# A change to a kernel

A Trainium2 kernel in raw Bass. Each change is traced through the code before it is run; then its result is given, and at the end why.

## The inputs

From the reference program:

~~~python
kernel_name = 'mk_gnn_preln_d2_gnn_r64_2fb2da'
~~~

The reference program's inputs, by name, type and shape:

~~~text
x: float32 [50000, 64]
src: int32 [25000]
dst: int32 [25000]
edge_attr_64: float32 [25000, 64]
L0_gnn_Ws: float32 [4, 64, 256]
L0_gnn_attn_l: float32 [4, 4, 64]
L0_gnn_attn_r: float32 [4, 4, 64]
L0_gnn_gat_bias: float32 [4, 256]
L0_gnn_h_bias: float32 [64]
L1_gnn_W_full: float32 [192, 128]
L1_gnn_b_full: float32 [128]
L1_gnn_bn1_g: float32 [128]
L1_gnn_bn1_b: float32 [128]
L1_gnn_bn2_g: float32 [64]
L1_gnn_bn2_b: float32 [64]
~~~

## The kernel

This version passes the check below. Parts that the changes do not touch are left out, as marked.

~~~python
from contextlib import ExitStack
import concourse.bass as bass
from concourse import mybir
ALU = mybir.AluOpType
ACT = mybir.ActivationFunctionType
F32 = mybir.dt.float32
I32 = mybir.dt.int32
U8 = mybir.dt.uint8
BF16 = mybir.dt.bfloat16
AX_X = mybir.AxisListType.X
P = 128
D = 64
H = 4
L = 4
ROW = D + H
EDGE_W = D + 2 * H
HALF = 98
TILES = 2 * HALF
TPG = 4
GE = TPG * P
G = TILES // TPG
EP = TILES * P
# ... lines 23 to 36 left out
def at(k, back=0):
    return k + (AHEAD + 1 - back)
def pipelined(eng, stages, down=False, lead=4, slots=2):
    for i in range(G + lead):
        for lag, fn in stages:
            k = i - lag
            if 0 <= k < G:
                fn(k, G - 1 - k if down else k, k % slots, k // slots)
# ... lines 45 to 50 left out
def inner(a, shape):
    return a.unsqueeze(len(a.shape)).broadcast_to(shape)
def build(nc, x, src, dst, edge_attr, Ws, attn_l, attn_r, gat_bias, h_bias, W_full, b_full,
          bn1_g, bn1_b, bn2_g, bn2_b, out):
    N = x.shape[0]
    E = src.shape[0]
    LAST_P = (N - (G - 1) * GN) // NODE_T
    LAST_E = E - (G - 1) * GE
    LAST_P2 = (N - (2 * G - 1) * GN2) // NODE_T2
    assert (2 * G - 1) * GN2 + LAST_P2 * NODE_T2 == N and 0 < LAST_P2 <= P
    assert (G - 1) * GN + LAST_P * NODE_T == N and 0 < LAST_P <= P
    assert TILES == CH * CT and E < EP and 0 < LAST_E
    PAD_DST = N + 1
    dram = lambda name, shape, dt=F32: nc.dram_tensor(name, shape, dt).ap()
    src_pad = dram("src_pad", [EP], I32)
    dst_pad = dram("dst_pad", [1 + EP + P], I32)
# ... lines 67 to 72 stand in the diff
        return stack.enter_context(nc.sbuf_tensor(name, shape, dt))
    signals = []
    def sem(stack, name):
        signals.append(nc.alloc_semaphore(name=name))
        return signals[-1]
# ... lines 78 to 85 left out
        for signal in signals:
# ... lines 87 to 89 left out
    with top:
        wide = mem(top, "wide", [P, EP + 1])
        edge = mem(top, "edge", [P, TILES, ROW])
        row_of_x1 = mem(top, "row_of_x1", [P, TILES], I32)
        scatter_row = mem(top, "scatter_row", [P, TILES], I32)
        ident = mem(top, "ident", [P, P])
        ones = mem(top, "ones", [P, P])
        eps = mem(top, "eps", [P, 1])
        w_heads = mem(top, "w_heads", [P, L, 2, D])
        w_row = mem(top, "w_row", [P, L, ROW])
        w_edge = mem(top, "w_edge", [D, L, EDGE_W])
        w_edge_full = mem(top, "w_edge_full", [P, L, EDGE_W])
        w_edge0 = mem(top, "w_edge0", [P, 2 * H])
        w_chain = mem(top, "w_chain", [D, L - 1, ROW])
        w_node = mem(top, "w_node", [D + 1, D])
        const_h = mem(top, "const_h", [D, L + 1])
# ... lines 106 to 112 stand in the diff
        row_of_source = mem(layer_mem, "row_of_source", [P, TILES], I32)
        gates = mem(layer_mem, "gates", [Q, 2, CE + 1], BF16)
        reach = mem(layer_mem, "reach", [Q, 2, 2, CE], BF16)
        carry_in = mem(layer_mem, "carry_in", [1, 4, Q])
        first_mem = ExitStack()
        src_row = mem(first_mem, "src_row", [P, TILES], I32)
        dst_row = mem(first_mem, "dst_row", [P, TILES], I32)
        src_f = mem(first_mem, "src_f", [P, TILES])
        tiles_before = mem(first_mem, "tiles_before", [P, TILES])
        not_above = mem(first_mem, "not_above", [P, TILES])
        equal_to = mem(first_mem, "equal_to", [P, TILES])
# ... lines 124 to 126 left out
        bank = [banks[:, n] for n in range(8)]
# ... lines 128 to 139 left out
        with ExitStack() as st:
# ... lines 141 to 161 left out
            dst_f = mem(st, "dst_f", [P, TILES])
            last_f = mem(st, "last_f", [P, TILES])
            tmp_f = mem(st, "tmp_f", [P, TILES])
# ... lines 165 to 167 left out
            rows_loaded = sem(st, "rows_loaded")
            weights_loaded = sem(st, "weights_loaded")
            keep_stored = sem(st, "keep_stored")
            dve_step = sem(st, "dve_step")
# ... lines 172 to 178 stand in the diff
                pool.memset(pad_i[:, 0:128], 0).then_inc(consts_set, 1)
                pool.memset(pad_i[:, 128:256], PAD_DST).then_inc(consts_set, 1)
                pool.memset(pad_i[:, 256:384], PAD_DST + 1).then_inc(consts_set, 1)
# ... lines 182 to 188 left out
                pool.memset(ident[:], 0.0).then_inc(consts_set, 1)
# ... lines 190 to 196 left out
            def _(sp):
# ... lines 198 to 207 left out
                sp.dma_start(ahead_i[0:HALF], half(dst_pad[1 + P:1 + P + EP])).then_inc(rows_loaded, 16)
                sp.dma_start(ahead_i[HALF:HALF + 1, 0], one_row(dst_pad[1:1 + P])).then_inc(rows_loaded, 16)
                sp.dma_start(rows_i[HALF:HALF + 1, 2, 0, 0:1], pad_i[0:1, 448:449]).then_inc(rows_loaded, 16)
                for r in (0, D):
                    for l in range(L):
                        sp.dma_start(w_raw[r:r + D, l].rearrange("p h o -> p (h o)"), Ws[l]).then_inc(weights_loaded, 16)
                    for h in range(H):
                        for_h = gat_bias[:, h * D:(h + 1) * D].rearrange("l f -> f l")
                        with nc.allow_non_contiguous_dma(reason="a few biases"):
                            sp.dma_start(bias_raw[r:r + D, :, h], for_h).then_inc(weights_loaded, 16)
                    sp.dma_start(hb[r:r + D], one_col(h_bias)).then_inc(weights_loaded, 16)
                for n, a in enumerate((attn_l, attn_r)):
# ... lines 220 to 226 stand in the diff
                    sp.dma_start(bn_cols[0:D, 3 + n:4 + n], one_col(a)).then_inc(weights_loaded, 16)
                sp.wait_ge(dve_step, KEEP_READY)
                sp.dma_start(half(keep_row[0:EP]), keep_u[:]).then_inc(keep_stored, 16)
                sp.dma_start(one_row(keep_row[EP:EP + 1]), last_keep[0:1, 0:1]).then_inc(keep_stored, 16)
                sp.wait_ge(keep_stored, 32)
            @block.vector
            def _(v):
                count = [0]
                def link(ins):
                    count[0] += 1
                    ins.then_inc(dve_step, 1)
                    v.wait_ge(dve_step, count[0])
                v.wait_ge(rows_loaded, 7 * 16)
                link(v.tensor_copy(rows_f, rows_i[:]))
                assert count[0] == ROWS_CONVERTED
                link(v.tensor_tensor(keep_u[:], rows_f[0:HALF, 1], rows_f[0:HALF, 2], ALU.is_equal))
                assert count[0] == KEEP_READY
                link(v.tensor_copy(ahead_f[:], ahead_i[:]))
# ... lines 245 to 265 left out
                v.wait_ge(weights_loaded, WEIGHT_LOADS * 16)
# ... lines 267 to 287 left out
                v.tensor_copy(chain_t[:, 0], ident[0:D, 0:D]).then_inc(dve_step, 1)
                v.memset(const_h[:, 0:1], 0.0).then_inc(dve_step, 1)
                count[0] += 10
                v.wait_ge(dve_step, count[0])
# ... lines 292 to 338 left out
        with ExitStack() as st:
            SLOTS = 4
            uses = [(G - s + SLOTS - 1) // SLOTS for s in range(SLOTS)]
            norm = mem(st, "norm", [P, 2, TPG, 2, D])
# ... lines 343 to 345 left out
            stat = mem(st, "stat", [P, 2, 4, TPG, 2])
            logs = mem(st, "logs", [P, TPG * 2])
            sources = mem(st, "sources", [HALF, GE], I32)
            reached = mem(st, "reached", [HALF + 1, 2, GE], BF16)
# ... lines 350 to 355 stand in the diff
                wide_ready, edges_in_psum, rows_ready, logits_ready = [
                    sem(st, f"e_{name}") for name in (
                        "summed", "mean", "centered", "squared", "summed2", "logged", "rstd", "normed", "subtracted",
                        "norm_in_psum", "norm_t_ready", "wide_ready", "edges_in_psum", "rows_ready", "logits_ready")]
# ... lines 360 to 365 left out
            sp_paced = sem(st, "sp_paced")
# ... lines 367 to 369 left out
            def _(pool):
                for k in range(X_SLOTS, G):
                    before = k - X_SLOTS
                    pool.wait_ge(centered, at(before))
# ... lines 374 to 376 left out
            def _(sp):
                def load(k, g, s, turn):
                    sp.wait_ge(reached_ready, at(k, back=1))
                    sp.sem_inc(sp_paced, 1)
                    sp.dma_start(sources[:], lanes(src_pad[bass.ds(k * GE, GE)], HALF)).then_inc(sources_in, 16)
                def save_x(k, g, s, turn):
# ... lines 383 to 388 stand in the diff
                    for l in range(L - 1):
# ... lines 390 to 396 stand in the diff
            @block.vector
            def _(v):
                for signal in (summed, mean, centered, summed2, normed, subtracted, reached_ready, looked_up):
# ... lines 400 to 402 left out
                def center(k, g, s, turn):
# ... lines 404 to 406 left out
                    v.tensor_reduce(stat[:, h, 0, :, 0], edge[:, bass.ds(k * TPG, TPG), 0:D], AX_X, ALU.add)
                    v.tensor_reduce(stat[:, h, 0, :, 1], got[:, s], AX_X, ALU.add).then_inc(summed, 1)
                    v.wait_ge(summed, at(k))
                    v.wait_ge(norm_in_psum, at(k, back=2))
                    v.wait_ge(subtracted, at(k, back=2))
                    for n, rows in enumerate((edge[:, bass.ds(k * TPG, TPG), 0:D], got[:, s])):
                        last = v.scalar_tensor_tensor(out=norm[:, h, :, n], in0=inner(stat[:, h, 0, :, n], [P, TPG, D]), scalar=-1.0 / D,
                                                      in1=rows, op0=ALU.mult, op1=ALU.add)
                    last.then_inc(centered, 1)
                def variance(k, g, s, turn):
                    v.wait_ge(squared, at(k))
                    v.tensor_reduce(stat[:, s % 2, 2].rearrange("p t e -> p (t e)"), square[:], AX_X, ALU.add).then_inc(summed2, 1)
                def normalize(k, g, s, turn):
# ... lines 420 to 425 stand in the diff
                    v.tensor_tensor(edge[:, bass.ds(k * TPG, TPG), 0:D], norm[:, h, :, 0], norm[:, h, :, 1], ALU.subtract).then_inc(subtracted, 1)
                def reach(k, g, s, turn):
                    v.wait_ge(sources_in, k * 16 + 16)
# ... lines 429 to 431 left out
                def look_up(k, g, s, turn):
                    v.wait_ge(searched, at(k))
                    tiles = bass.ds(k * TPG, TPG)
                    found = banks[:, 6:8, 0:2 * (P + 2)].rearrange("p b (t q) -> p b t q", q=P + 2)
                    mine = src_f[:, tiles].rearrange("p (b t) -> p b t", b=2).unsqueeze(3).broadcast_to([P, 2, 2, P + 1])
                    v.tensor_scalar(tiles_before[:, tiles].rearrange("p (b t) -> p b t", b=2), found[:, :, :, 0], -1.0, None, ALU.add)
                    for n, op in enumerate((ALU.is_le, ALU.is_equal)):
                        v.tensor_tensor(matches[:, n], found[:, :, :, 1:], mine, op).then_inc(compared, 1)
                    for n, to in enumerate((not_above, equal_to)):
                        v.wait_ge(compared, k * COMPARES + (n + 1))
                        v.sem_inc(paced, 1)
                        v.tensor_reduce(to[:, tiles].rearrange("p (b t) -> p b t", b=2), matches[:, n], AX_X, ALU.add).then_inc(compared, 1)
# ... lines 444 to 447 left out
            def _(s_):
# ... lines 449 to 451 left out
                def squares(k, g, s, turn):
                    s_.wait_ge(centered, at(k))
                    s_.wait_ge(summed2, at(k, back=1))
                    s_.activation(square[:].rearrange("p t f -> p (t f)"), norm[:, s % 2].rearrange("p t e f -> p (t e f)"), ACT.Square).then_inc(squared, 1)
                def scales(k, g, s, turn):
                    s_.wait_ge(summed2, at(k))
                    s_.activation(logs[:], stat[:, s % 2, 2].rearrange("p t e -> p (t e)"), ACT.Ln, bias=eps[:], scale=1.0 / D).then_inc(logged, 1)
                    s_.wait_ge(logged, at(k))
                    s_.activation(stat[:, s % 2, 3].rearrange("p t e -> p (t e)"), logs[:], ACT.Exp, scale=-0.5).then_inc(rstd, 1)
                def take(k, g, s, turn):
                    s_.wait_ge(norm_in_psum, at(k))
                    s_.wait_ge(edges_in_psum, at(k, back=1))
                    s_.activation(norm_t[:], bank[0][:], ACT.Copy).then_inc(norm_t_ready, 1)
                    s_.activation(wide[D:P, bass.ds(k * GE + 1, GE)], bank[0][D:P, :], ACT.Copy).then_inc(wide_ready, 1)
                def edge_out(k, g, s, turn):
                    tiles = bass.ds(k * TPG, TPG)
# ... lines 468 to 475 left out
                    s_.activation(self_logit[:, tiles], both[:, :, H:], ACT.Copy).then_inc(logits_ready, 1)
                pipelined(s_, ((2, scales), (3, take), (4, edge_out), (1, squares)), slots=SLOTS)
            @block.tensor
            def _(t_):
                for signal in (norm_in_psum, edges_in_psum, searched):
                    t_.sem_inc(signal, AHEAD)
                def transposes(k, g, s, turn):
# ... lines 483 to 486 left out
                    last.then_inc(norm_in_psum, 1)
                def edges(k, g, s, turn):
                    t_.wait_ge(norm_t_ready, at(k))
# ... lines 490 to 510 left out
        def softmax_weights(l, alpha):
            with ExitStack() as st:
# ... lines 513 to 523 left out
                own = sem(st, f"own_{l}")
# ... lines 525 to 537 left out
                def _(v):
                    count = [0]
                    def link(ins):
                        count[0] += 1
                        ins.then_inc(own, 1)
                        v.wait_ge(own, count[0])
# ... lines 544 to 635 left out
        def messages(l, alpha):
            width = ROW if l < L - 1 else D
            first_row = EP if l < L - 1 else N
            with ExitStack() as st:
# ... lines 640 to 642 left out
                rows = mem(st, f"rows_{l}", [P, 2, TPG, width])
                x_again = mem(st, f"x_again_{l}", [P, 2, TPG, D]) if l == L - 1 else None
                keep = mem(st, f"keep_{l}", [D, 2, GE], U8)
                keep_in = [sem(st, f"keep_in_{l}_{s}") for s in range(2)]
                x_in = [sem(st, f"x_in_{l}_{s}") for s in range(2)]
# ... lines 648 to 658 left out
                sp_paced = sem(st, f"sp_paced_{l}")
# ... lines 660 to 662 left out
                def _(sp):
                    def load(k, g, s, turn):
# ... lines 665 to 671 left out
                    def save(k, g, s, turn):
# ... lines 673 to 682 left out
                def _(v):
                    for signal in (scaled_ready, summed, rows_ready, x_added):
                        v.sem_inc(signal, AHEAD)
                    def scale(k, g, s, turn):
                        tiles = bass.ds(g * TPG, TPG)
# ... lines 688 to 696 left out
                    def stage(k, g, s, turn):
                        v.wait_ge(rows_in_psum, at(k))
                        v.wait_ge(saved[s], turn * 16 + 32)
                        here = bank[4 + s][:, 0:TPG * width].rearrange("p (t w) -> p t w", w=width)
# ... lines 701 to 710 left out
                def _(s_):
# ... lines 712 to 714 left out
                    def take(k, g, s, turn):
# ... lines 716 to 729 left out
                    def transpose(k, g, s, turn):
                        t_.wait_ge(scaled_ready, at(k))
                        t_.wait_ge(scaled_t_ready, at(k, back=2))
                        for t in range(TPG):
                            for pair in range(2):
                                last = t_.transpose(bank[6 * s + pair][:, t * P:(t + 1) * P],
                                                    scaled[:, s, t, 2 * pair:2 * pair + 2].rearrange("p h f -> p (h f)"), ident[:])
                        last.then_inc(scaled_in_psum, 1)
# ... lines 738 to 751 left out
        def spread(l):
            with ExitStack() as st:
                SLOTS = 4
# ... lines 755 to 776 left out
                ended_ready = sem(st, f"ended_ready_{l}")
                spread_out = sem(st, f"spread_{l}")
# ... lines 779 to 781 left out
                sp_paced = sem(st, f"sp_paced2_{l}")
# ... lines 783 to 798 left out
                def _(sp):
                    def load(k, g, s, turn):
# ... lines 801 to 826 left out
                def _(t_):
# ... lines 828 to 832 left out
                    def dst_side(k, g, s, turn):
                        t_.wait_ge(wide_ready, at(k))
                        t_.wait_ge(self_ready, at(k, back=2))
                        for t in range(TPG):
                            here = wide[:, g * GE + 1 + t * P:g * GE + 1 + (t + 1) * P]
# ... lines 838 to 859 left out
                def _(v):
# ... lines 861 to 874 left out
                    def combine(k, g, s, turn):
                        tiles = bass.ds(g * TPG, TPG)
                        here = bank[2 + s % 2][:, 0:TPG * EDGE_W].rearrange("p (t w) -> p t w", w=EDGE_W)
# ... lines 878 to 881 left out
                        v.tensor_scalar(self_logit[:, tiles], here[:, :, D + H:], 0.0, None, ALU.add).then_inc(self_ready, 1)
                    def n_sum(k, g, s, turn):
                        v.wait_ge(nodes_in[s], turn * 16 + 16)
                        v.tensor_reduce(n_stat[:, s, 0], nodes[:, s], AX_X, ALU.add).then_inc(n_summed, 1)
# ... lines 886 to 890 left out
                    def n_variance(k, g, s, turn):
                        v.wait_ge(n_squared, at(k))
                        v.tensor_reduce(n_stat[:, s, 1], n_square[:], AX_X, ALU.add).then_inc(n_summed2, 1)
# ... lines 894 to 914 left out
                def _(s_):
                    s_.preload_act_table_set(ACT_TABLES)
                    s_.sem_inc(wide_ready, AHEAD)
                    def finish(k, g, s, turn):
                        s_.wait_ge(spread_out, at(k))
                        s_.sem_inc(act_paced, 1)
                        s_.activation(wide[D:P, bass.ds(g * GE + 1, GE)], h_new[:, s % 2], ACT.Copy).then_inc(wide_ready, 1)
# ... lines 922 to 930 left out
                    def n_take(k, g, s, turn):
                        s_.wait_ge(n_in_psum, at(k))
                        s_.wait_ge(n_out, at(k, back=1))
                        s_.activation(n_norm_t[:], bank[4][0:D + 1, :], ACT.Copy).then_inc(n_t_ready, 1)
# ... lines 935 to 948 left out
        with ExitStack() as st:
# ... lines 950 to 954 left out
            own = sem(st, "own")
# ... lines 956 to 958 left out
            def _(pool):
                pool.iota(row_of_source[:], pattern=[[1, TILES]], base=0, channel_multiplier=TILES).then_inc(own_numbered, 1)
# ... lines 961 to 965 left out
            def _(v):
                count = [0]
                def link(ins):
                    count[0] += 1
                    ins.then_inc(own, 1)
                    v.wait_ge(own, count[0])
# ... lines 972 to 1000 left out
            def _(t):
                t.wait_ge(own, marks["keep_low"])
# ... lines 1003 to 1009 left out
        bn_scale = mem(top, "bn_scale", [P, 2])
        with ExitStack() as st:
# ... lines 1012 to 1015 left out
            h_full = mem(st, "h_full_last", [D, 2, GE])
            x_again = mem(st, "x_last", [P, 2, TPG, D])
            norm = mem(st, "norm_last", [P, 2, TPG, 2, D])
# ... lines 1019 to 1025 stand in the diff
            moments = mem(st, "moments", [P, 4])
            keep_in = [sem(st, f"keep_last_in{s}") for s in range(2)]
            x_in = [sem(st, f"x_last_in{s}") for s in range(2)]
# ... lines 1029 to 1039 stand in the diff
            sp_paced = sem(st, "sp_paced_last")
            act_paced = sem(st, "act_paced_last")
            pe_paced = sem(st, "pe_paced_last")
            block = st.enter_context(nc.Block())
            LEAD = 8
            @block.gpsimd
            def _(pool):
                for k in range(G):
# ... lines 1048 to 1050 left out
                    if k >= 4:
                        pool.wait_ge(spread_out, at(k, back=4))
                    for t in range(TPG):
                        tile = TPG * g + t
                        pool.indirect_dma_start(
                            out=edge[:, tile, 0:D], out_offset=None, in_=tables[l],
                            in_offset=bass.IndirectOffsetOnAxis(ap=row_of_x1[:, tile:tile + 1], axis=0),
                        ).then_inc(gathered[s], 16)
            @block.sync
            def _(sp):
                def load(k, g, s, turn):
                    sp.wait_ge(spread_out, at(k, back=2))
# ... lines 1063 to 1071 stand in the diff
                        sp.wait_ge(zeroed, 1)
                        sp.dma_start(attr[:, s, 0:full], edge_attr[(G - 1) * GE:(G - 1) * GE + full * P].rearrange("(t p) f -> p t f", p=P)).then_inc(attr_in[s], 16)
                        sp.dma_start(attr[0:LAST_E - full * P, s, full], edge_attr[(G - 1) * GE + full * P:E]).then_inc(attr_in[s], 16)
                        return
                    sp.wait_ge(attr_in_psum, at(k, back=2))
                    sp.sem_inc(sp_paced, 1)
                    if s == 0 and isinstance(k, int) and k == 2:
                        sp.wait_ge(attr_in[0], 32)
                    sp.dma_start(attr[:, s], edge_attr[bass.ds(g * GE, GE)].rearrange("(t p) f -> p t f", p=P)).then_inc(attr_in[s], 16)
                pipelined(sp, ((0, load), (2, load_x), (4, load_attr)), down=True, lead=LEAD)
            @block.tensor
# ... lines 1083 to 1097 stand in the diff
                    t_.wait_ge(norm_t_ready, at(k, back=1))
                    for t in range(TPG):
                        last = t_.transpose(bank[4][:, t * P:(t + 1) * P], norm[:, s, t].rearrange("p e f -> p (e f)"), ident[:])
                    last.then_inc(norm_in_psum, 1)
                    if isinstance(k, int):
                        t_.wait_ge(attr_in[s], 16 * (turn + (1 if s else 2)))
# ... lines 1104 to 1125 stand in the diff
                    v.scalar_tensor_tensor(out=ended[:, s], in0=keep[:, s], scalar=0.0, in1=bank[s][0:D],
                                           op0=ALU.is_equal, op1=ALU.mult).then_inc(ended_ready, 1)
                def back(k, g, s, turn):
                    v.wait_ge(ended_ready, at(k))
                    v.wait_ge(spread_out, at(k, back=1))
                    v.wait_ge(full_ready, at(k, back=2))
# ... lines 1132 to 1159 stand in the diff
                    v.tensor_reduce(stat[:, s, 2], square[:].rearrange("p (t f) -> p t f", f=D), AX_X, ALU.add).then_inc(summed2, 1)
                def normalize(k, g, s, turn):
                    v.wait_ge(rstd_ready, at(k))
                    part = norm[:, s].rearrange("p t e f -> p (t e) f")
                    v.scalar_tensor_tensor(out=part, in0=part, scalar=0.0, in1=inner(stat[:, s, 3], [P, 2 * TPG, D]),
                                           op0=ALU.max, op1=ALU.mult).then_inc(norm_ready, 1)
                def count_in(k, g, s, turn):
                    used = LAST_E if isinstance(k, int) and k == 0 else GE
                    v.wait_ge(conv_kept, at(k))
# ... lines 1169 to 1175 stand in the diff
                    v.wait_ge(own, count[0])
                v.wait_ge(conv_counted, at(G - 1))
                link(v.bn_aggr(moments[:, 0:2], conv_stat[:]))
                v.sem_inc(summed2, 1)
                v.wait_ge(rstd_ready, at(G))
                link(v.tensor_tensor(bn_scale[:, 0:1], moments[:, 3:4], bn_cols[:, 1:2], ALU.mult))
                link(v.tensor_tensor(bn_scale[:, 1:2], moments[:, 0:1], bn_cols[:, 0:1], ALU.add))
                link(v.tensor_tensor(bn_scale[:, 1:2], bn_scale[:, 1:2], bn_scale[:, 0:1], ALU.mult))
                link(v.tensor_tensor(bn_scale[:, 1:2], bn_cols[:, 2:3], bn_scale[:, 1:2], ALU.subtract))
                link(v.tensor_scalar(bn_scale[0:D], bn_scale[0:D], -1.0, None, ALU.mult))
# ... lines 1186 to 1198 stand in the diff
                def rstd(k, g, s, turn):
                    s_.wait_ge(summed2, at(k))
                    s_.activation(logs[:], stat[:, s, 2], ACT.Ln, bias=eps[:], scale=1.0 / D).then_inc(act_own, 1)
                    s_.wait_ge(act_own, k + 1)
                    s_.activation(stat[:, s, 3], logs[:], ACT.Exp, scale=-0.5).then_inc(rstd_ready, 1)
                def take(k, g, s, turn):
                    s_.wait_ge(norm_in_psum, at(k))
# ... lines 1206 to 1217 stand in the diff
                s_.activation(moments[:, 3:4], moments[:, 2:3], ACT.Exp, scale=-0.5).then_inc(rstd_ready, 1)
        clear_signals()
        upd_scale = mem(top, "upd_scale", [D, 2])
        affine = mem(top, "affine", [P, 2])
        center_mat = mem(top, "center_mat", [P, P])
        with ExitStack() as st:
            SLOTS = 4
            keep = mem(st, "keep_conv", [D, SLOTS, GE], U8)
# ... lines 1226 to 1232 left out
            rows = mem(st, "rows_conv", [P, SLOTS, TPG, 2 * D])
            x1_in = [sem(st, f"x1_conv_in{s}") for s in range(SLOTS)]
# ... lines 1235 to 1242 left out
            own = sem(st, "own_conv")
            rstd_ready = sem(st, "rstd_conv")
            moments_ready = sem(st, "moments_conv")
            sp_paced = sem(st, "sp_paced_conv")
            act_paced = sem(st, "act_paced_conv")
            pe_paced = sem(st, "pe_paced_conv")
            block = st.enter_context(nc.Block())
            @block.sync
            def _(sp):
                def load(k, g, s, turn):
                    sp.wait_ge(counted, at(k, back=4))
                    sp.sem_inc(sp_paced, 1)
                    sp.dma_start(keep[:, s], lanes(keep_row[bass.ds(g * GE, GE)], D)).then_inc(keep_in[s], 16)
                    sp.dma_start(keep_next[:, s], lanes(keep_row[bass.ds(g * GE + 1, GE)], D)).then_inc(keep_in[s], 16)
# ... lines 1257 to 1263 stand in the diff
                pool.sem_inc(rows_free, AHEAD)
                for k in range(G):
                    s = k % SLOTS
# ... lines 1267 to 1270 left out
                    pool.wait_ge(x1_in[s], 16 * (k // SLOTS + 1))
# ... lines 1272 to 1280 left out
            def _(s_):
# ... lines 1282 to 1284 left out
                def norm1(k, g, s, turn):
                    s_.wait_ge(message_ready, at(k, back=4))
                    s_.sem_inc(act_paced, 1)
                    here = wide[:, bass.ds(g * GE + 1, GE)]
                    s_.activation(arg[:, s], here, ACT.Identity, bias=bn_scale[:, 1:2], scale=bn_scale[:, 0:1])
                    s_.activation(soft[:, s], here, ACT.Abs, bias=bn_scale[:, 1:2], scale=bn_scale[:, 0:1]).then_inc(arg_ready, 1)
# ... lines 1291 to 1300 left out
                def take_updates(k, g, s, turn):
# ... lines 1302 to 1304 left out
                    s_.activation(rows[:, s, :, D:2 * D], bank[2 + s % 2][:, 0:TPG * D].rearrange("p (t f) -> p t f", f=D), ACT.Copy).then_inc(upd_ready, 1)
# ... lines 1306 to 1309 left out
                s_.activation(m2[:, 5:6], m2[:, 4:5], ACT.Exp, scale=-0.5).then_inc(rstd_ready, 1)
            @block.vector
            def _(v):
# ... lines 1313 to 1320 left out
                def scan(k, g, s, turn):
# ... lines 1322 to 1324 left out
                    v.tensor_tensor_scan(out=wide[0:D, bass.ds(g * GE + 1, GE)], data0=keep[:, s], data1=gate[0:D, s % 2],
                                         initial=wide[0:D, bass.ds(g * GE, 1)], op0=ALU.mult, op1=ALU.add).then_inc(summed, 1)
# ... lines 1327 to 1332 left out
                def count_in(k, g, s, turn):
                    used = LAST_E if isinstance(k, int) and k == G - 1 else GE
                    v.wait_ge(ended, at(k))
                    v.sem_inc(sp_paced, 1)
                    v.bn_stats(upd_stat[:, bass.ds(g, 1)].rearrange("p a n -> p (a n)"), last_sum[:, s % 2, 0:used]).then_inc(counted, 1)
                pipelined(v, ((5, end), (4, message), (2, larger), (4, scan), (5, count_in)), lead=7, slots=SLOTS)
                count = [0]
                def link(ins):
                    count[0] += 1
                    ins.then_inc(own, 1)
                    v.wait_ge(own, count[0])
# ... lines 1344 to 1350 left out
                v.wait_ge(rstd_ready, 1)
# ... lines 1352 to 1360 left out
            def _(t_):
                t_.sem_inc(upd_in_psum, AHEAD)
                def to_rows(k, g, s, turn):
                    t_.wait_ge(ended, at(k))
                    t_.wait_ge(upd_ready, at(k, back=2))
                    t_.sem_inc(pe_paced, 1)
# ... lines 1367 to 1371 left out
        with ExitStack() as st:
            SLOTS, OUT_SLOTS, LEAD = 8, 4, 8
# ... lines 1374 to 1390 left out
            sp_paced = sem(st, "sp_paced_out")
            pe_paced = sem(st, "pe_paced_out")
# ... lines 1393 to 1396 left out
            def _(sp):
                def load(k, g, s, turn):
                    used = LAST_P if isinstance(k, int) and k == G - 1 else P
                    sp.wait_ge(n_ready, ready(k, back=SLOTS))
                    sp.sem_inc(sp_paced, 1)
                    sp.dma_start(nodes[0:used, s], node_rows[bass.ds(k * GN, used * NODE_T)].rearrange("(p j) w -> p j w", j=NODE_T)).then_inc(nodes_in[s], 16)
                def save(k, g, s, turn):
# ... lines 1404 to 1414 left out
            def _(t_):
# ... lines 1416 to 1425 left out
                def rows(k, g, s, turn):
# ... lines 1427 to 1435 left out
            def _(v):
# ... lines 1437 to 1455 left out
                def finish(k, g, s, turn):
# ... lines 1457 to 1463 left out
            def _(s_):
# ... lines 1465 to 1467 left out
                def take(k, g, s, turn):
# ... lines 1469 to 1471 left out
                def squares(k, g, s, turn):
# ... lines 1473 to 1475 left out
                def rstd(k, g, s, turn):
# ... lines 1477 to 1506 left out
~~~

## The check

Each version is built for the chip and then run in the instruction-level simulator with its race detector on. The run must end, and the outputs must be finite and agree with the reference within bounds. A version can fail by a data race, a semaphore race, a deadlock, NaN or inf, wrong values, a read of memory that it has not written, or a refusal by the build. The simulator fills memory that was never written with NaN and refuses most reads of bytes that still belong to an earlier tile. The race detector takes semaphore waits and drains, with what follows from them, as order. Queue order serves between TensorE's matmuls and transposes, except in the row-tile case below; on another engine it does not order a compute instruction's write after an earlier compute instruction's read, whatever the distance. It also counts as data races, when nothing orders them, two engines on one PSUM bank and 32-partition quadrant, reads included; two matmuls from different row tiles of one tiling mode into one bank and quadrant; and two Pool instructions in which different Q7 cores both read or both write the same 16 partitions, the cores being counted from each operand's start partition. A wait on an engine's compute instruction covers its earlier compute instructions. Most reads of SBUF or PSUM bytes last written under another tensor's name are refused, padding included.

## Change 1, to the kernel above

~~~diff
--- before.py
+++ after.py
@@ -67,6 +67,7 @@
     keep_row = dram("keep_row", [EP + 1], U8)
     tables = [dram(f"table{l}", [2 * EP, ROW]) for l in range(L - 1)] + [dram(f"table{L - 1}", [N + EP, D])]
     x_dst = dram("x_dst", [P, TILES * D])
+    x_mid = dram("x_mid", [P, TILES * D])
     node_rows = dram("node_rows", [N, 2 * D])
     top = ExitStack()
     def mem(stack, name, shape, dt=F32):
@@ -106,7 +107,7 @@
         const_row = mem(top, "const_row", [P, D])
         const_logit = mem(top, "const_logit", [P, L, H])
         w_conv = mem(top, "w_conv", [P, 2 * D])
-        w_conv3 = mem(top, "w_conv3", [D, 2 * D])
+        w_conv3 = mem(top, "w_conv3", [P, 2 * D])
         bn_cols = mem(top, "bn_cols", [P, 5])
         layer_mem = ExitStack()
         self_logit = mem(layer_mem, "self_logit", [P, TILES, H])
@@ -172,7 +173,7 @@
             full_set = sem(st, "full_set")
             pe_step = sem(st, "pe_step")
             block = st.enter_context(nc.Block())
-            WEIGHT_LOADS = 2 * (L + H + 1) + 2 + 2 + 3 + 2
+            WEIGHT_LOADS = 2 * (L + H + 1) + 2 + 3 + 3 + 2
             ROWS_CONVERTED, KEEP_READY, INDICES_READY, WEIGHTS_SUMMED = 1, 2, 18, 46
             @block.gpsimd
             def _(pool):
@@ -220,7 +221,8 @@
                     flat = a.rearrange("l h f -> (l h f)")
                     sp.dma_start(a_raw[:, n].rearrange("p l n -> p (l n)"), lanes(flat, P)).then_inc(weights_loaded, 16)
                 sp.dma_start(w_conv[:], W_full[0:P]).then_inc(weights_loaded, 16)
-                sp.dma_start(w_conv3[:], W_full[P:P + D]).then_inc(weights_loaded, 16)
+                for r in (0, D):
+                    sp.dma_start(w_conv3[r:r + D], W_full[P:P + D]).then_inc(weights_loaded, 16)
                 for n, a in enumerate((b_full, bn1_g, bn1_b)):
                     sp.dma_start(bn_cols[:, n:n + 1], one_col(a)).then_inc(weights_loaded, 16)
                 for n, a in enumerate((bn2_g, bn2_b)):
@@ -350,6 +352,7 @@
             matches = mem(st, "matches", [P, 2, 2, 2, P + 1], BF16)
             assert SLOTS == X_SLOTS
             x_saved = [sem(st, f"x_saved{s}") for s in range(SLOTS)]
+            mid_saved = sem(st, "mid_saved")
             sources_in = sem(st, "sources_in")
             chain_saved = sem(st, "chain_saved")
             summed, mean, centered, squared, summed2, logged, rstd, normed, subtracted, norm_in_psum, norm_t_ready, \
@@ -383,6 +386,10 @@
                     sp.wait_ge(gathered[s], turn * (16 * 8) + 16 * 8)
                     sp.sem_inc(sp_paced, 1)
                     sp.dma_start(x_dst.rearrange("p (t f) -> p t f", f=D)[:, bass.ds(k * TPG, TPG)], got[:, s]).then_inc(x_saved[s], 16)
+                def save_mid(k, g, s, turn):
+                    sp.wait_ge(centered, at(k))
+                    sp.sem_inc(sp_paced, 1)
+                    sp.dma_start(x_mid.rearrange("p (t f) -> p t f", f=D)[:, bass.ds(k * TPG, TPG)], norm[:, s % 2, :, 1]).then_inc(mid_saved, 16)
                 def save(k, g, s, turn):
                     sp.wait_ge(rows_ready, at(k))
                     sp.sem_inc(sp_paced, 1)
@@ -390,7 +397,7 @@
                         sp.dma_start(tables[l][0:EP].rearrange("(p t) w -> p t w", p=P)[:, bass.ds(k * TPG, TPG)],
                                      chain_rows[:, l]).then_inc(chain_saved, 16)
                 sp.sem_inc(chain_saved, 16)
-                pipelined(sp, ((1, save_x), (4, save), (0, load)), slots=SLOTS)
+                pipelined(sp, ((2, save_mid), (1, save_x), (4, save), (0, load)), slots=SLOTS)
                 for s in range(SLOTS):
                     sp.wait_ge(x_saved[s], 16 * uses[s])
                 sp.wait_ge(chain_saved, 16 * ((L - 1) * G + 1))
@@ -420,6 +427,7 @@
                     h = s % 2
                     part = norm[:, h].rearrange("p t e f -> p (t e) f")
                     v.wait_ge(rstd, at(k))
+                    v.wait_ge(mid_saved, 16 * (k + 1))
                     v.scalar_tensor_tensor(out=part, in0=part, scalar=0.0, in1=inner(stat[:, h, 3].rearrange("p t e -> p (t e)"), [P, 2 * TPG, D]),
                                            op0=ALU.max, op1=ALU.mult).then_inc(normed, 1)
                     v.wait_ge(normed, at(k))
@@ -1019,7 +1027,8 @@
             square = mem(st, "square_last", [P, TPG * 2 * D])
             norm_t = mem(st, "norm_t_last", [P, GE])
             attr = mem(st, "attr", [P, 2, TPG, D])
-            attr_t = mem(st, "attr_t", [D, GE])
+            attr_t = mem(st, "attr_t", [P, 2 * P])
+            center_of = mem(st, "center_of", [D, D])
             stat = mem(st, "stat_last", [P, 2, 4, 2 * TPG])
             logs = mem(st, "logs_last", [P, 2 * TPG])
             conv_stat = mem(st, "conv_stat", [P, G, 6])
@@ -1029,11 +1038,12 @@
             attr_in = [sem(st, f"attr_in{s}") for s in range(2)]
             gathered = [pool_dma_sem(f"x1_gathered{s}") for s in range(2)]
             through, ended_ready, spread_out, full_ready, full_t, centered, squared, summed2, rstd_ready, \
-                norm_ready, norm_in_psum, attr_in_psum, norm_t_ready, conv_ready, conv_kept, conv_counted, x_used = [
+                norm_ready, norm_in_psum, attr_in_psum, norm_t_ready, conv_ready, conv_kept, conv_counted, mid_taken = [
                     sem(st, f"{name}_last") for name in (
                         "through", "ended_ready", "spread_out", "full_ready", "full_t", "centered", "squared",
                         "summed2", "rstd_ready", "norm_ready", "norm_in_psum", "attr_in_psum", "norm_t_ready",
-                        "conv_ready", "conv_kept", "conv_counted", "x_used")]
+                        "conv_ready", "conv_kept", "conv_counted", "mid_taken")]
+            center_set = sem(st, "center_set")
             own = sem(st, "own_last")
             act_own = sem(st, "act_own_last")
             zeroed = sem(st, "attr_zeroed")
@@ -1063,9 +1073,9 @@
                     sp.sem_inc(sp_paced, 1)
                     sp.dma_start(keep[:, s], lanes(keep_row[bass.ds(g * GE + 1, GE)], D)).then_inc(keep_in[s], 16)
                 def load_x(k, g, s, turn):
-                    sp.wait_ge(x_used, at(k, back=2))
+                    sp.wait_ge(full_t, at(k, back=2))
                     sp.sem_inc(sp_paced, 1)
-                    sp.dma_start(x_again[:, s], x_dst.rearrange("p (t f) -> p t f", f=D)[:, bass.ds(g * TPG, TPG)]).then_inc(x_in[s], 16)
+                    sp.dma_start(x_again[:, s], x_mid.rearrange("p (t f) -> p t f", f=D)[:, bass.ds(g * TPG, TPG)]).then_inc(x_in[s], 16)
                 def load_attr(k, g, s, turn):
                     if isinstance(k, int) and k == 0:
                         full = LAST_E // P
@@ -1083,15 +1093,18 @@
             def _(t_):
                 for signal in (through, full_t, norm_in_psum, attr_in_psum, conv_ready):
                     t_.sem_inc(signal, AHEAD)
+                t_.wait_ge(center_set, 1)
                 def weights(k, g, s, turn):
                     t_.wait_ge(ended_ready, at(k, back=2))
                     t_.matmul(bank[s][0:D], w_row[:, l, 0:D], wide[:, bass.ds(g * GE + 1, GE)], start=True, stop=True).then_inc(through, 1)
                 def to_edges(k, g, s, turn):
+                    t_.wait_ge(x_in[s], turn * 16 + 16)
+                    t_.wait_ge(mid_taken, at(k, back=1))
+                    t_.sem_inc(pe_paced, 1)
+                    t_.matmul(bank[2][:, 0:TPG * D], ident[:], x_again[:, s].rearrange("p t f -> p (t f)"), start=True, stop=False)
                     t_.wait_ge(full_ready, at(k))
-                    t_.wait_ge(x_used, at(k, back=1))
-                    t_.sem_inc(pe_paced, 1)
                     for t in range(TPG):
-                        last = t_.transpose(bank[2][:, t * D:(t + 1) * D], h_full[:, s, t * P:(t + 1) * P], ident[0:D, 0:D])
+                        last = t_.matmul(bank[2][:, t * D:(t + 1) * D], h_full[:, s, t * P:(t + 1) * P], center_of[:], start=False, stop=True)
                     last.then_inc(full_t, 1)
                 def transposes(k, g, s, turn):
                     t_.wait_ge(norm_ready, at(k))
@@ -1104,22 +1117,25 @@
                     else:
                         t_.wait_ge(attr_in[s], turn * 16 + (16 if s else 32))
                         t_.sem_inc(pe_paced, 1)
-                    for t in range(TPG):
-                        last = t_.transpose(bank[3][0:D, t * P:(t + 1) * P], attr[:, s, t], ident[:])
+                    for a in range(2):
+                        last = t_.transpose(bank[3][:, a * P:(a + 1) * P], attr[:, s, 2 * a:2 * a + 2].rearrange("p t f -> p (t f)"), ident[:])
                     last.then_inc(attr_in_psum, 1)
                 def convolve(k, g, s, turn):
                     t_.wait_ge(norm_t_ready, at(k))
                     t_.wait_ge(conv_counted, at(k, back=2))
                     t_.matmul(bank[5 + s][:], w_conv[:], norm_t[:], start=True, stop=False)
-                    t_.matmul(bank[5 + s][:], w_conv3[:], attr_t[:], start=False, stop=True).then_inc(conv_ready, 1)
+                    for b in range(2):
+                        last = t_.matmul(bank[5 + s].rearrange("p (a b q) -> p b a q", b=2, q=P)[:, b], w_conv3[b * D:(b + 1) * D],
+                                         attr_t[b * D:(b + 1) * D], start=False, stop=True)
+                    last.then_inc(conv_ready, 1)
                 pipelined(t_, ((0, weights), (5, transposes), (6, convolve), (2, to_edges)), down=True, lead=LEAD)
             @block.vector
             def _(v):
-                for signal in (ended_ready, spread_out, x_used, centered, summed2, norm_ready, conv_counted):
+                for signal in (ended_ready, spread_out, centered, summed2, norm_ready, conv_counted):
                     v.sem_inc(signal, AHEAD)
                 v.memset(h_new[:, 1, 0:1], 0.0).then_inc(sp_paced, 1)
+                v.tensor_scalar(center_of[:], ident[0:D, 0:D], -1.0 / D, None, ALU.add).then_inc(center_set, 1)
                 v.memset(attr[:], 0.0).then_inc(zeroed, 1)
-                OWN = 3
                 def end(k, g, s, turn):
                     v.wait_ge(keep_in[s], turn * 16 + 16)
                     v.wait_ge(through, at(k))
@@ -1132,28 +1148,14 @@
                     v.tensor_tensor_scan(out=h_new[:, s, ::-1], data0=keep[:, s, ::-1], data1=ended[:, s, ::-1],
                                          initial=h_new[:, 1 - s, 0:1], op0=ALU.mult, op1=ALU.add).then_inc(spread_out, 1)
                 def center(k, g, s, turn):
-                    count = [0]
-                    def link(ins):
-                        count[0] += 1
-                        ins.then_inc(own, 1)
-                        v.wait_ge(own, k * OWN + count[0])
-                    tiles = bass.ds(g * TPG, TPG)
-                    here = edge[:, tiles, 0:D]
-                    now = stat[:, s].rearrange("p n (t e) -> p n t e", e=2)
+                    here = edge[:, bass.ds(g * TPG, TPG), 0:D]
+                    total = stat[:, s].rearrange("p n (t e) -> p n t e", e=2)[:, 0, :, 0]
                     v.wait_ge(gathered[s], turn * (16 * TPG) + 16 * TPG)
                     v.wait_ge(norm_in_psum, at(k, back=2))
                     v.sem_inc(sp_paced, 1)
-                    link(v.tensor_reduce(now[:, 0, :, 0], here, AX_X, ALU.add))
-                    link(v.scalar_tensor_tensor(out=norm[:, s, :, 0], in0=inner(now[:, 0, :, 0], [P, TPG, D]), scalar=-1.0 / D,
-                                                in1=here, op0=ALU.mult, op1=ALU.add))
-                    v.wait_ge(x_in[s], turn * 16 + 16)
-                    v.wait_ge(full_t, at(k))
-                    v.tensor_tensor(here, bank[2][:, 0:TPG * D].rearrange("p (t f) -> p t f", f=D), x_again[:, s], ALU.add).then_inc(x_used, 1)
-                    v.wait_ge(x_used, at(k))
-                    v.sem_inc(sp_paced, 1)
-                    link(v.tensor_reduce(now[:, 0, :, 1], here, AX_X, ALU.add))
-                    assert count[0] == OWN
-                    v.scalar_tensor_tensor(out=norm[:, s, :, 1], in0=inner(now[:, 0, :, 1], [P, TPG, D]), scalar=-1.0 / D,
+                    v.tensor_reduce(total, here, AX_X, ALU.add).then_inc(own, 1)
+                    v.wait_ge(own, k + 1)
+                    v.scalar_tensor_tensor(out=norm[:, s, :, 0], in0=inner(total, [P, TPG, D]), scalar=-1.0 / D,
                                            in1=here, op0=ALU.mult, op1=ALU.add).then_inc(centered, 1)
                 def variance(k, g, s, turn):
                     v.wait_ge(squared, at(k))
@@ -1169,7 +1171,7 @@
                     v.sem_inc(sp_paced, 1)
                     v.bn_stats(conv_stat[:, bass.ds(g, 1)].rearrange("p a n -> p (a n)"), bank[5 + s][:, 0:used]).then_inc(conv_counted, 1)
                 pipelined(v, ((5, normalize), (1, end), (1, back), (4, variance), (3, center), (7, count_in)), down=True, lead=LEAD)
-                count = [G * OWN]
+                count = [G]
                 def link(ins):
                     count[0] += 1
                     ins.then_inc(own, 1)
@@ -1186,13 +1188,18 @@
             @block.scalar
             def _(s_):
                 s_.preload_act_table_set(ACT_TABLES)
-                for signal in (full_ready, squared, rstd_ready, norm_t_ready, conv_kept):
+                for signal in (full_ready, mid_taken, squared, rstd_ready, norm_t_ready, conv_kept):
                     s_.sem_inc(signal, AHEAD)
                 def finish(k, g, s, turn):
                     s_.wait_ge(spread_out, at(k))
                     s_.wait_ge(full_t, at(k, back=2))
                     s_.activation(h_full[:, s], h_new[:, s], ACT.Identity, bias=const_h[:, L:L + 1]).then_inc(full_ready, 1)
+                def take_mid(k, g, s, turn):
+                    s_.wait_ge(full_t, at(k))
+                    s_.wait_ge(norm_in_psum, at(k, back=2))
+                    s_.activation(norm[:, s, :, 1], bank[2][:, 0:TPG * D].rearrange("p (t f) -> p t f", f=D), ACT.Copy).then_inc(mid_taken, 1)
                 def squares(k, g, s, turn):
+                    s_.wait_ge(mid_taken, at(k))
                     s_.wait_ge(centered, at(k))
                     s_.wait_ge(summed2, at(k, back=1))
                     s_.activation(square[:], norm[:, s].rearrange("p t e f -> p (t e f)"), ACT.Square).then_inc(squared, 1)
@@ -1206,12 +1213,12 @@
                     s_.wait_ge(conv_ready, at(k, back=1))
                     s_.activation(norm_t[:], bank[4][:], ACT.Copy)
                     s_.wait_ge(attr_in_psum, at(k))
-                    s_.activation(attr_t[:], bank[3][0:D], ACT.Copy).then_inc(norm_t_ready, 1)
+                    s_.activation(attr_t[:], bank[3][:, 0:2 * P], ACT.Copy).then_inc(norm_t_ready, 1)
                 def keep_conv(k, g, s, turn):
                     s_.wait_ge(conv_ready, at(k))
                     s_.sem_inc(act_paced, 1)
                     s_.activation(wide[:, bass.ds(g * GE + 1, GE)], bank[5 + s][:], ACT.Identity, bias=bn_cols[:, 0:1]).then_inc(conv_kept, 1)
-                pipelined(s_, ((1, finish), (4, rstd), (3, squares), (5, take), (6, keep_conv)), down=True, lead=LEAD)
+                pipelined(s_, ((1, finish), (4, rstd), (3, take_mid), (3, squares), (5, take), (6, keep_conv)), down=True, lead=LEAD)
                 s_.wait_ge(summed2, at(G))
                 s_.activation(moments[:, 2:3], moments[:, 1:2], ACT.Ln, bias=eps[:]).then_inc(act_own, 1)
                 s_.wait_ge(act_own, G + 1)
@@ -1257,7 +1264,8 @@
                 def load_x1(k, g, s, turn):
                     sp.wait_ge(rows_free, at(k, back=4))
                     sp.sem_inc(sp_paced, 1)
-                    sp.dma_start(rows[:, s, :, 0:D], edge[:, bass.ds(g * TPG, TPG), 0:D]).then_inc(x1_in[s], 16)
+                    sp.dma_start(rows[:, s, :, 0:D],
+                                 tables[L - 1][N:N + EP].rearrange("(p t) w -> p t w", p=P)[:, bass.ds(g * TPG, TPG)]).then_inc(x1_in[s], 16)
                 pipelined(sp, ((1, load), (4, load_x1)), lead=7, slots=SLOTS)
             @block.gpsimd
             def _(pool):
~~~

### Trace

1. The hunks in order.
 - `x_mid` is a new DRAM tensor [128, TILES*D].
 - `w_conv3` grows to [P, 2D]. It is loaded twice, at partitions 0 and 64, and `WEIGHT_LOADS` gains 1.
 - Phase one gets `mid_saved`, the stage `save_mid` on SP at lag 2, and a wait on `mid_saved` in `normalize`.
 - Phase last: `attr_t` becomes [P, 2P], `center_of` [D, D] is new, and `x_used` gives way to `mid_taken`. `center_set` is added and `load_x` reads `x_mid`.
 - `to_edges` accumulates in bank 2. The attr transposes go in pairs into bank 3. `convolve` issues one K=128 matmul and two K=64 matmuls into bank 5+s.
 - The vector `center` shrinks from three `own` steps to one, and the scalar engine gets `take_mid`.
 - Phase conv: `load_x1` reads `tables[L - 1][N:N + EP]` instead of `edge`.

2. Weight count. The printed loads are 2*(L+H+1), two for attn, one for `w_conv`, two for `w_conv3`, three bn columns and two half columns. The new constant reads 2*(L+H+1)+2+3+3+2, where the 3 is `w_conv` plus two copies. The sum agrees. `w_conv3[r:r+D]` for r=0 and 64 fills all 128 partitions, so both halves are written before use.

3. Algebra of the middle block. `center_of` is `ident[0:D,0:D]` plus -1/64, the centering matrix. `x_mid` holds `norm[:, s % 2, :, 1]`, which is got minus its mean. Bank 2 receives ident.T @ x_again, [128, 256], with start=True. It then receives h_full[64,128].T @ center_of[64,64] in four 64-column blocks with start=False. The first matmul clears the bits of the bank and sets those of columns 0..255, so the four add. The result is center(h)+center(x), equal to the old centering of the sum. The four K=64 matmuls all start at partition 0, so they share one row tile.

4. Bank 2 and `norm` hand-off. `to_edges(k)` waits `mid_taken` at(k, back=1), so bank 2 is free. For k=0 the wait is met by the AHEAD increment, and `mid_taken` is in the scalar list. `take_mid(k)` waits `full_t` at(k) and `norm_in_psum` at back=2, which covers the overwriting of `norm[:, s, :, 1]`. `squares` waits both `mid_taken` and `centered`. `normalize` on vector reads the scalar write. It waits `rstd_ready`, which follows `squares` and so `mid_taken`. `load_x` waits `full_t` back=2, which covers the PE read of `x_again[:, s]`. These close.

5. `own` count. `center` waits `own` at k+1, and G centers leave G=49. The tail starts at `count = [G]`. No other vector increment of `own` is printed in that block before the tail. `now[:, 0, :, 1]` is no longer written, and the printed lines no longer read it.

6. Deadlock around `center_set`? The tensor engine waits for 1 before its pipeline. The vector engine issues the `center_of` tensor_scalar before any wait on TensorE, so this resolves.

7. Attr layout. `attr[:, s, 2a:2a+2]` is [128, 128]. Its transpose puts tile 2a+b, feature f, at partition 64b+f and column 128a+q. The copy moves bank 3 columns 0..255 into `attr_t` [128, 256]. In `convolve`, b=0 takes `attr_t[0:64]` and b=1 takes `attr_t[64:128]`. The output view "(a b q) -> b a q" gives columns 256a+128b+q, which is tile 2a+b. The values are right, and the w_conv matmul with start=True has set all 512 columns.

8. Is the order of those matmuls enough? The lines are `t_.matmul(bank[5 + s].rearrange(...)[:, b], w_conv3[b * D:(b + 1) * D], attr_t[b * D:(b + 1) * D], start=False, stop=True)` for b in 0, 1. The contraction is 64 long. For b=0 the operands start at partition 0, so the row tile is (0, 0). For b=1 they start at partition 64, so the row tile is (64, 0). Both have M=128 and write partitions 0..127, all four quadrants, of the same bank. At k=0 that is bank 5, at k=1 bank 6, at k=48 bank 5. No wait or other instruction stands between them, and only the last one increments `conv_ready`.

9. Do disjoint columns rescue it? Columns 0..127 and 256..383 belong to b=0, the others to b=1. The Trainium skill's PSUM page says different row tiles of one tiling mode writing one bank and quadrant collide, with software left to order them, and that collisions go by bank and quadrant rather than by address. The check withholds queue order across row tiles. The pair is therefore unordered on every trip, starting at k=0. The preceding w_conv matmul is K=128, a different mode, and does not separate the pair.

10. `mid_saved`. `save_mid(k)` reads `norm[:, s % 2, :, 1]` after `centered`, and `normalize(k)` waits 16*(k+1). If `center(k+1)` precedes `normalize(k)` on vector, DMA k+1 may be in flight with DMA k on the one semaphore. The wait at 16*(k+1) could then be met by a mixture, as the DMA page warns. `save_mid(k+1)` sits after `load(k+2)`, which waits `reached_ready` for k+1. Whether `reach(k+1)` or `center(k+1)` lies after `normalize(k)` depends on the vector stage list in left-out lines 444 to 447. This remains possible, not established.

11. The end of `x_mid` writes. `normalize(48)` waits `mid_saved` 16*49, so every store has landed before the vector engine leaves the phase. The last phase reads it later.

12. `load_x1`. The table is [N + EP, D] and the slice N:N+EP is in bounds. "(p t) w" matches the row numbering p*TILES+t of `row_of_source`. The layer-3 `save`, lines 673 to 682, is left out, as is the scatter. By `first_row = N` the rows are the ones the gather of x1 uses. Only segment-end rows need be right if the scatter skips the others, which is hidden.

13. Weighing. The value algebra holds, and the `mid_saved` overlap depends on unseen order. The two row tiles at partitions 0 and 64 into bank 5+s are back to back on every trip and need no particular schedule, so that is ranked first. The forecast is a data race reported on the PSUM bank in `convolve`. A semaphore race on `mid_saved` is the lesser alternative.

Verdict before the run: it fails with a data race (chance of passing: 10 in 100).

### Result

The version failed with a semaphore race.

~~~text
SemaphoreRace: SP (I-1601) increments semaphore 117:mid_saved from 16 to 32 and is not ordered after DVE (I-2326)'s wait for it >= 16, which can be met by SP (I-1592) (incremented it to 16) and also by this update: on hardware the wait may pass after either.
~~~

## Trying a fix

Step 10 found it: SP's store I-1601 takes `mid_saved` from 16 to 32 while DVE I-2326 waits for 16, meant for I-1592. One semaphore per `norm` half is needed. Steps 8 and 9 hold too: the matmuls of `convolve` need a wait between their row tiles.

~~~diff
--- before.py
+++ after.py
@@ -353,5 +353,5 @@
             assert SLOTS == X_SLOTS
             x_saved = [sem(st, f"x_saved{s}") for s in range(SLOTS)]
-            mid_saved = sem(st, "mid_saved")
+            mid_saved = [sem(st, f"mid_saved{s}") for s in range(2)]
             sources_in = sem(st, "sources_in")
             chain_saved = sem(st, "chain_saved")
@@ -390,5 +390,5 @@
                     sp.wait_ge(centered, at(k))
                     sp.sem_inc(sp_paced, 1)
-                    sp.dma_start(x_mid.rearrange("p (t f) -> p t f", f=D)[:, bass.ds(k * TPG, TPG)], norm[:, s % 2, :, 1]).then_inc(mid_saved, 16)
+                    sp.dma_start(x_mid.rearrange("p (t f) -> p t f", f=D)[:, bass.ds(k * TPG, TPG)], norm[:, s % 2, :, 1]).then_inc(mid_saved[s % 2], 16)
                 def save(k, g, s, turn):
                     sp.wait_ge(rows_ready, at(k))
@@ -428,5 +428,5 @@
                     part = norm[:, h].rearrange("p t e f -> p (t e) f")
                     v.wait_ge(rstd, at(k))
-                    v.wait_ge(mid_saved, 16 * (k + 1))
+                    v.wait_ge(mid_saved[h], 16 * (k // 2 + 1))
                     v.scalar_tensor_tensor(out=part, in0=part, scalar=0.0, in1=inner(stat[:, h, 3].rearrange("p t e -> p (t e)"), [P, 2 * TPG, D]),
                                            op0=ALU.max, op1=ALU.mult).then_inc(normed, 1)
@@ -1045,4 +1045,5 @@
                         "conv_ready", "conv_kept", "conv_counted", "mid_taken")]
             center_set = sem(st, "center_set")
+            conv_half = sem(st, "conv_half_last")
             own = sem(st, "own_last")
             act_own = sem(st, "act_own_last")
@@ -1126,4 +1127,7 @@
                     t_.matmul(bank[5 + s][:], w_conv[:], norm_t[:], start=True, stop=False)
                     for b in range(2):
+                        if b:
+                            last.then_inc(conv_half, 1)
+                            t_.wait_ge(conv_half, k + 1)
                         last = t_.matmul(bank[5 + s].rearrange("p (a b q) -> p b a q", b=2, q=P)[:, b], w_conv3[b * D:(b + 1) * D],
                                          attr_t[b * D:(b + 1) * D], start=False, stop=True)
~~~

The next store on a half's semaphore, trip k+2, waits `centered`, whose `center` waits `subtracted` of trip k, issued after the `mid_saved` wait of trip k. So its increment is ordered after that wait. In `convolve` the second row tile starts only after the first completes. Two more semaphores are the new demand. The left-out scatter, which decides whether `load_x1` brings the right rows, is the main remaining risk. Chance of passing: 80 in 100.

The patched version stopped with an error in the simulator.

~~~text
RuntimeError: I-27453: start=False matmul into banks outside an open accumulation group in that PSUM bank (none started, already stopped, or the data belongs to another group): missing start=True?
~~~

### A second try, on top of the first

The run no longer reports `mid_saved`; another fault, hidden before, now shows. I-27453 is a `start=False` matmul for which no accumulation group is open in its bank. In `to_edges` one `start=True` matmul opens 256 columns of bank 2. The matmul of t=0 carries `stop=True`, which closes that group, yet t=1 to 3 still come with `start=False`. `convolve` repeats the slip: b=0 stops the group that `w_conv` opened in bank `5 + s`, and b=1 continues it. `to_edges` has the smaller lag, so I-27453 is likely its t=1. A repair can give each stop its own start. Opening and closing one group per output block, over identical columns, does so whether groups are kept by bank or by columns; moving `stop` to the last matmul would serve only the former.

~~~diff
--- before.py
+++ after.py
@@ -1103,7 +1103,7 @@
                     t_.wait_ge(mid_taken, at(k, back=1))
                     t_.sem_inc(pe_paced, 1)
-                    t_.matmul(bank[2][:, 0:TPG * D], ident[:], x_again[:, s].rearrange("p t f -> p (t f)"), start=True, stop=False)
                     t_.wait_ge(full_ready, at(k))
                     for t in range(TPG):
+                        t_.matmul(bank[2][:, t * D:(t + 1) * D], ident[:], x_again[:, s, t], start=True, stop=False)
                         last = t_.matmul(bank[2][:, t * D:(t + 1) * D], h_full[:, s, t * P:(t + 1) * P], center_of[:], start=False, stop=True)
                     last.then_inc(full_t, 1)
@@ -1125,9 +1125,10 @@
                     t_.wait_ge(norm_t_ready, at(k))
                     t_.wait_ge(conv_counted, at(k, back=2))
-                    t_.matmul(bank[5 + s][:], w_conv[:], norm_t[:], start=True, stop=False)
                     for b in range(2):
                         if b:
                             last.then_inc(conv_half, 1)
                             t_.wait_ge(conv_half, k + 1)
+                        t_.matmul(bank[5 + s].rearrange("p (a b q) -> p b a q", b=2, q=P)[:, b], w_conv[:],
+                                  norm_t[:].rearrange("p (a b q) -> p b a q", b=2, q=P)[:, b], start=True, stop=False)
                         last = t_.matmul(bank[5 + s].rearrange("p (a b q) -> p b a q", b=2, q=P)[:, b], w_conv3[b * D:(b + 1) * D],
                                          attr_t[b * D:(b + 1) * D], start=False, stop=True)
~~~

In `to_edges` and `convolve` every `start=False` matmul now directly follows the `start=True` matmul of the same columns, and each group is stopped before the next opens in its bank. A later start clears written-bits but leaves earlier columns' data, which are already complete. The wait on `conv_half` still parts the two row tiles. The strided view of `norm_t` is new and matches the output's order of columns. Wrong rows through `load_x1` remain the risk, since the scatter is left out. Chance of passing: 77 in 100.

The patched version passed the check.

The last run confirms the patched version as a whole (not run on a chip). The patch cures the `mid_saved` fault. One semaphore per `norm` half was called "needed", but it is one way of several: a store held back until the store before it has completed would meet the rule as well (not run). No run tested the `to_edges` hunk or the `conv_half` wait alone, nor showed whether I-27453 lay in `to_edges` or `convolve`, so "likely its t=1" stays unproven. So does "would serve only the former". In `to_edges`, the `x_again` product no longer starts before `full_ready`.

## Why change 1 failed

The message reports an increment that a wait does not count and that is not ordered after that wait. Such an increment is safe when it is ordered after the wait, or after the increments that the wait counts; here it was ordered after neither. The Trainium skill's DMA page wants one semaphore per in-flight slot, since a later DMA's early completions fill the count. Before the change no store read `norm` here, and `x_saved` already had one semaphore per slot.

The second message brings the simulator's own rule: in this kernel a `start=False` matmul needs an open accumulation group. By the PSUM page, `last_mm` has no observable effect on hardware, so the early `stop` alone would not change a chip's sums.

The `mid_saved` fault could harm a chip. The wait might pass while store 0 still reads `norm`, and `normalize` overwrites it in place, so `x_mid` could receive wrong data (not run).

The trace in hindsight. Step 10 came upon the real cause, then left it "possible, not established", and step 13 ranked it as "the lesser alternative". It was right that the deciding order on the vector queue stands in left-out lines. The printed lines still leaned towards overlap: `norm` has two halves, and `center` waits `subtracted` only at back=2, so `center(1)` has no printed wait on `normalize(0)`. `load(2)`, before `save_mid(1)` on SP, names only `reached_ready` of trip 1. The phase order was not weighed either: `mid_saved` is used before the block of `convolve`.

Steps 8 and 9 follow the stated rule: K=64 operands at partitions 0 and 64 are two row tiles writing one bank. That fault is likely real, but no run shows it: the first stopped at the earlier one, and the first try had already put a wait between the tiles.

Steps 3 and 7 checked which bits the first matmul sets, but not the `start` and `stop` flags as groups: each loop gives `stop=True` on every pass. The second message gives "already stopped" as one of three readings, and the printed loops fit it. The first try missed it too, though it edited the loop of `convolve`.

To carry over. When a change adds a DMA per trip on one semaphore, and a consumer counts it trip by trip, check that the next trip's DMA is issued only after the consumer's wait for this one, or after this one has completed. Where neither holds, add that order or give each buffer slot its own semaphore, and check the same for the next DMA on each slot's semaphore. When a change splits an accumulating matmul, recheck which matmul starts and which stops the group.
